# A change to a kernel

A Trainium2 kernel in raw Bass. Each change is traced through the code before it is run; then its result is given, and at the end why.

## The inputs

From the reference program:

~~~python
kernel_name = 'mk_cond_resid_d2_seqx_r4_108ae1'
~~~

The reference program's inputs, by name, type and shape:

~~~text
x: float32 [8, 256, 1024]
condB_coeff: float32 [8]
itok_B_6_15: int32 [8]
mask_Bx4096x4096_ik1: int32 [8, 1024, 1024]
L0_cond_W: float32 [1024, 1024]
L0_cond_b: float32 [1024]
L1_cond_base_weight: float32 [1024, 1024]
L1_cond_base_bias: float32 [1024]
L1_cond_lora_A_w: float32 [32, 16, 1024]
L1_cond_lora_B_w: float32 [32, 1024, 16]
~~~

## The kernel

This version passes the check below. Parts that the changes do not touch are left out, as marked.

~~~python
from contextlib import ExitStack
import concourse.bass as bass
from concourse import mybir
F32 = mybir.dt.float32
F32R = mybir.dt.float32r
I32 = mybir.dt.int32
ALU = mybir.AluOpType
ACT = mybir.ActivationFunctionType
P = 128
Q = 32
HALF = 512
def two_layer_kernel(nc, x, coeff, ids, mask, W0, b0, W1, b1, lora_a, lora_b, out):
    NB, S, D = x.shape
    NL, R, _ = lora_a.shape
    KT = D // P
    TG = HALF // P
    ST = S // P
    NS = NB * KT
    MS = 4
    WS = 3
    W0S = 3
    W1S = 3
    assert (NB, S, D, R) == (8, 256, 1024, 16) and NB * R == P
    Z0, L1B, HB, TB = 0, 4, 6, (5, 7)
    units = [("w0", 0, 0, 0), ("w0", 0, 1, 1), ("x", 0, 0, 2), ("x", 0, 1, 6), ("x", 1, 0, 3), ("x", 1, 1, 7),
             ("w0", 1, 0, 0), ("w0", 1, 1, 1), ("w1", 0, 0, 2), ("w1", 0, 1, 3), ("w0", 2, 0, TB[0]), ("w0", 2, 1, TB[1])]
    for n in range(1, KT):
        if 1 < n < KT - 1:
            units += [("w0", n + 1, h, TB[h]) for h in range(2)]
        if n in (4, 5):
            units.append(("b", 0, n - 4, TB[1]))
        units += [("w1", n, h, TB[h]) for h in range(2)]
        if n == 2:
            units += [("a", 0, 0, HB), ("a", 0, 1, TB[0])]
    WR = R + D + R
    EDGES = (0, 352, 696, D + R)
    ZB = ((0, 2, 3), (1, 6, 7))
    number = {u[:3]: n for n, u in enumerate(units)}
    def w1_place(c):
        return c if c < 3 else (c - 3) % 2
    def w1_last(c):
        return c - 3 if c < 5 else c - 2
    def copied(u):
        return sum(v[0] == "w0" for v in units[:u + 1])
    def parted(u):
        return sum(v[0] in ("w1", "a", "b") for v in units[:u + 1])
    def x_split(b, g):
        return 4 + 2 * (b - 1) + 2 - g
    def first_split(st, g):
        return 2 * st + g + 1
    def first_lo_split(st, g):
        return 2 * g + st + 1
    def l1_bank(n):
        if n < KT:
            return TB[0] if n == 0 else L1B
        return L1B + n % 2
    def z_cut(b, j):
        g = j if b % 2 == 0 else 2 - j
        lo, hi = EDGES[g], EDGES[g + 1]
        if b % 2 == 0:
            skip = R if j == 0 else 0
            return slice(lo, hi), slice(skip, hi - lo), slice(lo + skip - R, hi - R), slice(0, R)
        end = hi - R if j == 0 else hi
        return slice(R + lo, R + hi), slice(0, end - lo), slice(lo, end), slice(hi - lo - R, hi - lo)
    def sums_before(b):
        return 4 + 6 * (b - 1) if b else 0
    def moves_before(b):
        return 2 + 3 * (b - 1) if b else 0
    def stores_before(b):
        return 2 + 3 * (b - 1) if b else 0
    def h_hi_before(b):
        return 3 + 2 * (b - 1) if b else 0
    with ExitStack() as ctx:
        def sb(name, shape, dt=F32):
            return ctx.enter_context(nc.sbuf_tensor(name, shape, dt))
        def sem(name):
            return ctx.enter_context(nc.semaphore(name))
        w0t = sb("w0t", [P, KT, KT, P])
        w1hi = sb("w1hi", [P, KT, WR], F32R)
        w1lo = sb("w1lo", [P, KT, WR], F32R)
        whi = sb("whi", [P, WS, KT, P], F32R)
        wlo = sb("wlo", [P, WS, KT, P], F32R)
        wm = sb("wm", [P, MS, D])
        xraw_at = nc.sbuf_base
        xraw = sb("xraw", [P, S // Q, S])
        xrows = nc.alloc_sbuf_tensor_at("xrows", [P, ST, D], F32, offset=xraw_at)
        xt_at = nc.sbuf_base
        xt = sb("xt", [P, TG, S])
        zeros = nc.alloc_sbuf_tensor_at("zeros", [P, HALF], F32R, offset=xt_at)
        xhl_at = nc.sbuf_base
        xhl = sb("xhl", [P, 2, KT, 2 * S], F32R)
        w0raw = nc.alloc_sbuf_tensor_at("w0raw", [P, W0S, D], F32, offset=xhl_at + KT * 2 * S * 4)
        bsort = nc.alloc_sbuf_tensor_at("bsort", [P, KT, P], F32, offset=xhl_at + KT * 2 * S * 4 + W0S * D * 4)
        yhl = sb("yhl", [P, 2, 2 * S], F32R)
        ysum_at = nc.sbuf_base
        ysum = sb("ysum", [P, 2, S])
        b0row = nc.alloc_sbuf_tensor_at("b0row", [KT, P], F32, offset=ysum_at)
        zst_at = nc.sbuf_base
        zst = sb("zst", [P, ST, D])
        w1raw = [nc.alloc_sbuf_tensor_at(f"w1raw{s}", [P, KT, P], F32, offset=zst_at + s * 4096 if s < 2 else xt_at) for s in range(W1S)]
        braw = sb("braw", [P, D])
        bt_at = nc.sbuf_base
        bt = sb("bt", [P, D], F32R)
        araw = nc.alloc_sbuf_tensor_at("araw", [P, D], F32, offset=bt_at)
        ht = sb("ht", [P, S], F32R)
        at = sb("at", [P, KT, 2 * P], F32R)
        h_row = sb("h_row", [P, ST, R])
        bhl_at = nc.sbuf_base
        bhl = sb("bhl", [P, 2, D], F32R)
        b1raw = nc.alloc_sbuf_tensor_at("b1raw", [1, D], F32, offset=bhl_at)
        b1lo = nc.alloc_sbuf_tensor_at("b1lo", [1, D], F32R, offset=bhl_at)
        b1hi = nc.alloc_sbuf_tensor_at("b1hi", [1, D], F32R, offset=bhl_at + D * 4)
        ident = sb("ident", [P, P])
        b0col = sb("b0col", [P, KT])
# ... lines 115 to 119 left out
        ps = ctx.enter_context(nc.psum_tensor("ps", [P, 8, HALF], F32))
# ... lines 121 to 124 left out
        coeff_made = sem("coeff_made")
        b0_in = sem("b0_in")
        b1_in = sem("b1_in")
        x_in = sem("x_in")
        rows_in = [sem(f"rows_in{st}") for st in range(ST)]
        mask_in = [sem(f"mask_in{s}") for s in range(MS)]
        w0_in = [sem(f"w0_in{c}") for c in range(KT)]
        w1_in = [sem(f"w1_in{c}") for c in range(KT)]
        a_in = sem("a_in")
        b_in = sem("b_in")
        bias_moved = sem("bias_moved")
        bt_in = sem("bt_in")
        z_stored = [sem(f"z_stored{st}") for st in range(ST)]
        ident_set = sem("ident_set")
        consts_set = sem("consts_set")
        w0_eyed = sem("w0_eyed")
        w1_eyed = sem("w1_eyed")
        b0_turned = sem("b0_turned")
        b0_moved = sem("b0_moved")
        b_sorted = sem("b_sorted")
        unit_turned = sem("unit_turned")
        w0_copied = sem("w0_copied")
        parts_hi = sem("parts_hi")
        parts_lo = sem("parts_lo")
        bias_hi = sem("bias_hi")
        bias_lo = sem("bias_lo")
        x_turned = sem("x_turned")
        x_hi = sem("x_hi")
        x_lo = sem("x_lo")
        first_made = sem("first_made")
        first_hi = sem("first_hi")
        first_lo = sem("first_lo")
# ... lines 157 to 176 left out
        def part_views(u, part):
            kind, c, h, bank = units[u]
            src = ps[:, bank, :]
            if kind == "w1":
                return (w1hi, w1lo)[part][:, c, R + h * HALF:R + (h + 1) * HALF], src
            if kind == "a":
                dst = at[:, 4 * h:4 * h + 4, :].rearrange("p k (b two r) -> p k b two r", b=NB, two=2)
                return dst[:, :, :, part, :], src.rearrange("p (k b r) -> p k b r", k=4, b=NB)
            dst = bhl[:, part, :].rearrange("p (m o) -> p o m", o=KT)[:, 4 * h:4 * h + 4, :]
            return dst, src.rearrange("p (o m) -> p o m", o=4)
        @block.sync
        def _(sp):
            def load_mask(n):
                b, c = divmod(n, KT)
                s = n % MS
                if n >= MS:
                    sp.wait_ge(w_lo, n - MS + 1)
                src = mask[b].rearrange("(p k) o -> p k o", k=KT)[:, :, c * P:(c + 1) * P]
                dst = wm[:, s, :].bitcast(I32).rearrange("p (k o) -> p k o", k=KT)
                sp.dma_start(dst, src).then_inc(mask_in[s], 16)
            def load_x(b):
                if b == 1:
                    sp.wait_ge(unit_turned, number["x", 1, 1] + 1)
                else:
                    sp.wait_ge(x_turned, 2 * (b - 1))
                for a in range(4):
                    src = x[b, :, a * S:(a + 1) * S].rearrange("(n q) f -> q n f", q=Q)
                    sp.dma_start(xraw[a * Q:(a + 1) * Q, :, :], src).then_inc(x_in, 16)
            def load_w0(c):
                s = c % W0S
                if c >= W0S:
                    sp.wait_ge(unit_turned, number["w0", c - W0S, 1] + 1)
                sp.dma_start(w0raw[:, s, :], W0[c * P:(c + 1) * P, :]).then_inc(w0_in[c], 16)
            def load_w1(c):
                if c == 2:
                    sp.wait_ge(unit_turned, number["w0", 1, 0] + 1)
                elif c > 2:
                    sp.wait_ge(unit_turned, number["w1", w1_last(c), 1] + 1)
                src = W1.rearrange("(m p) k -> p m k", p=P)[:, :, c * P:(c + 1) * P]
                sp.dma_start(w1raw[w1_place(c)][:, :, :], src).then_inc(w1_in[c], 16)
            def read_names(adapters):
                return [sp.value_load(id_row[0:1, e:e + 1], min_val=0, max_val=NL - 1) for e in adapters]
            def load_a(adapters):
                for e in adapters:
                    src = lora_a[bass.ds(names[e], 1)].rearrange("e r d -> (e r) d")
                    sp.dma_start(araw[e * R:(e + 1) * R, :], src).then_inc(a_in, 16)
            def load_b(adapters):
                for e in adapters:
                    src = lora_b[bass.ds(names[e], 1)].rearrange("e (p o) r -> (e p) (o r)", p=P)
                    sp.dma_start(braw[:, e * P:(e + 1) * P], src).then_inc(b_in, 16)
            def move_bias():
                sp.wait_ge(consts_set, 3)
                sp.wait_ge(bias_hi, 1)
                sp.dma_start(bt[80:81, :].bitcast(F32), b1hi[:, :].bitcast(F32)).then_inc(bias_moved, 16)
                sp.wait_ge(bias_lo, 1)
                sp.dma_start(bt[81:82, :].bitcast(F32), b1lo[:, :].bitcast(F32)).then_inc(bias_moved, 16)
            def load_bt(b):
                if b == 0:
                    sp.wait_ge(parts_lo, parted(number["b", 0, 1]))
                else:
                    sp.wait_ge(z_done, sums_before(b))
                rows = slice(b * R, (b + 1) * R)
                for r in range(0, 80, R):
                    sp.dma_start(bt[r:r + R, :].bitcast(F32), bhl[rows, 0, :].bitcast(F32)).then_inc(bt_in, 16)
                sp.dma_start(bt[96:96 + R, :].bitcast(F32), bhl[rows, 1, :].bitcast(F32)).then_inc(bt_in, 16)
            def store_z(b, q):
                st = q // 2 if b == 0 else q // 3
                if q % 2 == 0:
                    sp.wait_ge(z_moved_act, moves_before(b) + q // 2 + 1)
                else:
                    sp.wait_ge(z_moved_dve, moves_before(b) + q // 2 + 1)
                cols = slice(q % 2 * HALF, (q % 2 + 1) * HALF) if b == 0 else z_cut(b, q % 3)[2]
                sp.dma_start(out[b, st * P:(st + 1) * P, cols], zst[:, st, cols]).then_inc(z_stored[st], 16)
            load_w0(0)
            load_mask(0)
            for st in range(ST):
                sp.dma_start(xrows[:, st, :], x[0, st * P:(st + 1) * P, :]).then_inc(rows_in[st], 16)
            sp.dma_start(b0row[:, :], b0.rearrange("(c p) -> c p", p=P)).then_inc(b0_in, 16)
            load_w0(1)
            load_mask(1)
            sp.wait_ge(ids_in, 16)
            names = read_names(range(0, 4))
            load_w1(0)
            load_w0(2)
            names += read_names(range(4, NB))
            load_w1(1)
            load_mask(2)
            load_w0(3)
            load_w1(2)
            load_a(range(0, 4))
            load_mask(3)
            load_a(range(4, NB))
            load_w0(4)
            sp.dma_start(b1raw[:, :], b1.rearrange("(e o) -> e o", e=1)).then_inc(b1_in, 16)
            for n in range(KT):
                if 0 < n < KT - 2:
                    load_w1(n + 2)
                load_mask(n + 4)
                if n + 5 < KT:
                    load_w0(n + 5)
                if n == 1:
                    move_bias()
                if n == 2:
# ... lines 280 to 284 left out
            for n in range(KT, NS):
# ... lines 286 to 288 left out
                if c == 0:
                    for q in range(4 if b == 1 else 6):
                        store_z(b - 1, q)
                    load_bt(b)
                if c == 1 and b < NB - 1:
                    load_x(b + 1)
            for q in range(6):
                store_z(NB - 1, q)
            for st in range(ST):
                sp.wait_ge(z_stored[st], 16 * stores_before(NB))
        @block.gpsimd
        def _(pool):
            def eye_w0(c):
                s = c % W0S
                pool.wait_ge(w0_in[c], 16)
                diag = w0raw[:, s, c * P:(c + 1) * P]
                nc.gpsimd.tensor_tensor(diag, diag, ident[:, :], ALU.add).then_inc(w0_eyed, 1)
            def eye_w1(c):
                pool.wait_ge(w1_in[c], 16)
                diag = w1raw[w1_place(c)][:, c, :]
                nc.gpsimd.tensor_tensor(diag, diag, ident[:, :], ALU.add).then_inc(w1_eyed, 1)
            def place_a(b):
                if b == 1:
                    pool.wait_ge(parts_lo, parted(number["a", 0, 1]))
                elif b >= 3:
                    pool.wait_ge(l2_done, KT * (b - 1))
                slot = 0 if b % 2 == 0 else R + D
                for part, row in enumerate((w1hi, w1lo)):
                    nc.gpsimd.tensor_copy(row[:, :, slot:slot + R],
                                          at[:, :, (2 * b + part) * R:(2 * b + part + 1) * R].bitcast(F32)).then_inc(a_placed, 1)
            nc.gpsimd.memset(zeros[:, :].bitcast(F32), 0.0).then_inc(consts_set, 1)
            nc.gpsimd.memset(ht[:, :].bitcast(F32), 1.0).then_inc(consts_set, 1)
            nc.gpsimd.memset(ident[:, :], 0.0).then_inc(ident_set, 1)
            pool.wait_ge(ident_set, 1)
            nc.gpsimd.affine_select(out=ident[:, :], in_=ident[:, :], compare_op=ALU.not_equal, fill=1.0, base=0,
                                    pattern=[[-1, P]], channel_multiplier=1).then_inc(ident_set, 1)
            pool.wait_ge(ident_set, 2)
            eye_w0(0)
            eye_w0(1)
            eye_w1(0)
            eye_w0(2)
            eye_w1(1)
            eye_w0(3)
            eye_w1(2)
            eye_w0(4)
            pool.wait_ge(b1_in, 16)
            nc.gpsimd.tensor_copy(b1hi[:, :], b1raw[:, :]).then_inc(bias_hi, 1)
            pool.wait_ge(bias_hi, 1)
            nc.gpsimd.tensor_tensor(b1lo[:, :], b1raw[:, :], b1hi[:, :].bitcast(F32), ALU.subtract).then_inc(bias_lo, 1)
            pool.wait_ge(unit_turned, number["a", 0, 1] + 1)
            nc.gpsimd.memset(bt[:, :].bitcast(F32), 0.0).then_inc(consts_set, 1)
            eye_w1(3)
            eye_w0(5)
            pool.wait_ge(b_in, 16 * NB)
            nc.gpsimd.tensor_copy(bsort[:, :, :].rearrange("p o (b r) -> p o b r", b=NB),
                                  braw[:, :].rearrange("p (b o r) -> p o b r", b=NB, o=KT)).then_inc(b_sorted, 1)
            eye_w0(6)
            eye_w1(4)
            eye_w0(7)
            eye_w1(5)
            eye_w1(6)
            eye_w1(7)
            place_a(1)
            place_a(2)
            pool.wait_ge(z_done, sums_before(1))
            nc.gpsimd.memset(ht[0:80, :].bitcast(F32), 0.0).then_inc(h_cleared, 1)
            for b in range(3, NB):
                place_a(b)
        @block.scalar
        def _(act):
            def copy_w0(c, h):
                u = number["w0", c, h]
                act.wait_ge(unit_turned, u + 1)
                nc.scalar.activation(w0t[:, c, 4 * h:4 * h + 4, :],
                                     ps[:, units[u][3], :].rearrange("p (t o) -> p t o", t=TG),
                                     ACT.Copy).then_inc(w0_copied, 1)
            def split_hi(kind, c, h):
                u = number[kind, c, h]
                act.wait_ge(unit_turned, u + 1)
                if kind == "b":
                    act.wait_ge(bias_moved, 32)
                dst, src = part_views(u, 0)
                nc.scalar.activation(dst, src, ACT.Copy).then_inc(parts_hi, 1)
            def chunk_hi(n):
                act.wait_ge(w_made, n + 1)
                if n >= WS:
                    act.wait_ge(l1_done, n - WS + 1)
                b = n // KT
                nc.scalar.activation(whi[:, n % WS, :, :], wm[:, n % MS, :].rearrange("p (k o) -> p k o", k=KT),
                                     ACT.Identity, bias=cs_minus[:, b:b + 1]).then_inc(w_hi, 1)
            def half_chunk_hi(n, g):
                if g == 0:
                    act.wait_ge(first_made, n + 1)
                else:
                    act.wait_ge(w_made, n + 1)
                k = slice(g * TG, (g + 1) * TG)
                op = nc.scalar.activation(whi[:, n, k, :], wm[:, n, g * HALF:(g + 1) * HALF].rearrange("p (k o) -> p k o", k=TG),
                                          ACT.Identity, bias=cs_minus[:, 0:1])
                if g == 0:
                    op.then_inc(first_hi, 1)
                else:
                    op.then_inc(w_hi, 1)
            def rows_hi(b, g):
                act.wait_ge(x_turned, 2 * (b - 1) + 2 - g)
                if b == 1 and g == 1:
                    act.wait_ge(unit_turned, max(number["w0", 5, 1], number["b", 0, 1]) + 1)
                elif b == 1:
                    act.wait_ge(unit_turned, number["w0", KT - 1, 1] + 1)
                if b >= 2:
                    act.wait_ge(l1_done, KT * (b - 1))
                nc.scalar.activation(xhl[:, b % 2, g * TG:(g + 1) * TG, 0:S], xt[:, :, :], ACT.Copy).then_inc(x_hi, 1)
            def first_rows_hi(st, g):
                u = number["x", st, g]
                act.wait_ge(unit_turned, u + 1)
                nc.scalar.activation(xhl[:, 0, g * TG:(g + 1) * TG, st * P:(st + 1) * P],
                                     ps[:, units[u][3], :].rearrange("p (k m) -> p k m", k=TG),
                                     ACT.Copy).then_inc(x_hi, 1)
            def half_y(n):
                act.wait_ge(l1_done, n + 1)
                if n == 0:
                    act.wait_ge(b0_moved, 1)
                if n >= 2:
                    act.wait_ge(y_lo, n - 1)
                nc.scalar.activation(ysum[:, n % 2, :], ps[:, l1_bank(n), S:2 * S], ACT.Identity,
                                     bias=b0col[:, n % KT:n % KT + 1]).then_inc(y_half, 1)
            def y_parts_hi(n):
                act.wait_ge(y_made, n + 1)
                if n >= 2:
                    act.wait_ge(l2_done, n - 1)
                nc.scalar.activation(yhl[:, n % 2, 0:S], ysum[:, n % 2, :], ACT.Copy).then_inc(y_hi, 1)
            def first_h_parts_hi():
                act.wait_ge(h_done, 1)
                act.wait_ge(consts_set, 2)
                nc.scalar.activation(ht[0:2 * R, :], ps[0:2 * R, HB, 0:S], ACT.Copy).then_inc(h_hi, 1)
                nc.scalar.activation(ht[64:64 + R, :], ps[0:R, HB, S:2 * S], ACT.Copy).then_inc(h_hi, 1)
                act.wait_ge(h_hi, 1)
                nc.scalar.activation(ht[96:96 + R, :], ht[0:R, :].bitcast(F32), ACT.Copy).then_inc(h_hi, 1)
            def move_h(b):
                act.wait_ge(h_done, b + 1)
                if b >= 2:
                    act.wait_ge(h_turned, b - 1)
                cut = z_cut(b, 0)[3]
                nc.scalar.activation(h_row[:, :, :], ps[:, ZB[0][0]:ZB[1][0] + 1, cut],
                                     ACT.Copy).then_inc(h_moved, 1)
            def h_parts_hi(b):
                act.wait_ge(h_turned, b)
                act.wait_ge(h_cleared, 1)
                act.wait_ge(z_done, sums_before(b))
                nc.scalar.activation(ht[0:R, :], ps[0:R, l1_bank(KT * b + 9), 0:S], ACT.Copy).then_inc(h_hi, 1)
                act.wait_ge(h_hi, h_hi_before(b) + 1)
                nc.scalar.activation(ht[96:96 + R, :], ht[0:R, :].bitcast(F32), ACT.Copy).then_inc(h_hi, 1)
            def first_move_z(st):
                act.wait_ge(z_done, 2 * st + 1)
                nc.scalar.activation(zst[:, st, 0:HALF], ps[:, Z0 + 2 * st, :], ACT.Copy).then_inc(z_moved_act, 1)
            def move_z(b, q):
                st, j = divmod(q, 3)
                act.wait_ge(z_done, sums_before(b) + q + 1)
                act.wait_ge(z_stored[st], 16 * stores_before(b))
                _, cut, cols, _ = z_cut(b, j)
                nc.scalar.activation(zst[:, st, cols], ps[:, ZB[st][j], cut], ACT.Copy).then_inc(z_moved_act, 1)
# ... lines 449 to 451 left out
            copy_w0(0, 1)
            act.wait_ge(coeff_made, 2)
            half_chunk_hi(0, 0)
            first_rows_hi(0, 0)
# ... lines 456 to 459 left out
            copy_w0(1, 0)
            copy_w0(1, 1)
            half_chunk_hi(1, 0)
            half_chunk_hi(1, 1)
            half_y(0)
            y_parts_hi(0)
            split_hi("w1", 0, 0)
            split_hi("w1", 0, 1)
            for n in range(1, KT):
                if n + 1 < KT:
                    copy_w0(n + 1, 0)
                    copy_w0(n + 1, 1)
                if n == 3:
                    y_parts_hi(2)
                half_y(n)
                if n in (4, 5):
                    split_hi("b", 0, n - 4)
                chunk_hi(n + 1)
                if n != 2:
# ... lines 479 to 513 left out
        def _(dve):
            def split_lo(kind, c, h):
                u = number[kind, c, h]
                dve.wait_ge(parts_hi, parted(u))
                hi, src = part_views(u, 0)
                lo, _ = part_views(u, 1)
                nc.vector.tensor_tensor(lo, src, hi.bitcast(F32), ALU.subtract).then_inc(parts_lo, 1)
            def turn_rows(b, g):
                dve.wait_ge(x_in, 64 * b)
                dve.wait_ge(x_lo, x_split(b, g) - 1)
                if b == 1:
                    dve.wait_ge(unit_turned, number["w1", 2, 1] + 1)
                nc.vector.transpose(xt[:, :, :].rearrange("p t (n q) -> p n t q", q=Q),
                                    xraw[:, :, :].rearrange("p n (i k) -> p n k i", k=KT)[:, :, g * TG:(g + 1) * TG, :]).then_inc(x_turned, 1)
            def rows_lo(b, g):
                dve.wait_ge(x_hi, x_split(b, g))
                k = slice(g * TG, (g + 1) * TG)
                nc.vector.tensor_tensor(xhl[:, b % 2, k, S:2 * S], xt[:, :, :], xhl[:, b % 2, k, 0:S].bitcast(F32),
                                        ALU.subtract).then_inc(x_lo, 1)
            def first_rows_lo(st, g):
                u = number["x", st, g]
                dve.wait_ge(x_hi, first_split(st, g))
                k = slice(g * TG, (g + 1) * TG)
                nc.vector.tensor_tensor(xhl[:, 0, k, S + st * P:S + (st + 1) * P],
                                        ps[:, units[u][3], :].rearrange("p (k m) -> p k m", k=TG),
                                        xhl[:, 0, k, st * P:(st + 1) * P].bitcast(F32), ALU.subtract).then_inc(x_lo, 1)
            def make_w(n):
                b, c = divmod(n, KT)
                dve.wait_ge(mask_in[n % MS], 16 * (n // MS + 1))
                if b == 0:
                    dve.wait_ge(w0_copied, 2 * (c + 1))
                chunk = wm[:, n % MS, :]
                nc.vector.scalar_tensor_tensor(chunk, chunk.bitcast(I32), cs_twice[:, b:b + 1], w0t[:, c, :, :].rearrange("p k o -> p (k o)"),
                                               ALU.mult, ALU.add).then_inc(w_made, 1)
            def chunk_lo(n):
                dve.wait_ge(w_hi, n + 1)
                s = n % WS
                b = n // KT
                nc.vector.scalar_tensor_tensor(wlo[:, s, :, :], wm[:, n % MS, :].rearrange("p (k o) -> p k o", k=KT),
                                               cs_minus[:, b:b + 1], whi[:, s, :, :].bitcast(F32),
                                               ALU.add, ALU.subtract).then_inc(w_lo, 1)
            def half_make_w(n, g):
                dve.wait_ge(mask_in[n], 16)
                dve.wait_ge(w0_copied, 2 * n + g + 1)
                half = wm[:, n, g * HALF:(g + 1) * HALF]
                op = nc.vector.scalar_tensor_tensor(half, half.bitcast(I32), cs_twice[:, 0:1],
                                                    w0t[:, n, g * TG:(g + 1) * TG, :].rearrange("p k o -> p (k o)"), ALU.mult, ALU.add)
                if g == 0:
                    op.then_inc(first_made, 1)
                else:
                    op.then_inc(w_made, 1)
            def half_chunk_lo(n, g):
                if g == 0:
                    dve.wait_ge(first_hi, n + 1)
                else:
                    dve.wait_ge(w_hi, n + 1)
                k = slice(g * TG, (g + 1) * TG)
                op = nc.vector.scalar_tensor_tensor(wlo[:, n, k, :], wm[:, n, g * HALF:(g + 1) * HALF].rearrange("p (k o) -> p k o", k=TG),
                                                    cs_minus[:, 0:1], whi[:, n, k, :].bitcast(F32), ALU.add, ALU.subtract)
                if g == 0:
                    op.then_inc(first_lo, 1)
                else:
                    op.then_inc(w_lo, 1)
            def make_y(n):
                dve.wait_ge(y_half, n + 1)
                row = ysum[:, n % 2, :]
                nc.vector.tensor_tensor(row, ps[:, l1_bank(n), 0:S], row, ALU.add).then_inc(y_made, 1)
            def y_parts_lo(n):
                dve.wait_ge(y_hi, n + 1)
                nc.vector.tensor_tensor(yhl[:, n % 2, S:2 * S], ysum[:, n % 2, :], yhl[:, n % 2, 0:S].bitcast(F32),
                                        ALU.subtract).then_inc(y_lo, 1)
            def first_h_parts_lo():
                dve.wait_ge(h_hi, 2)
                nc.vector.tensor_tensor(ht[32:32 + 2 * R, :], ps[0:2 * R, HB, 0:S], ht[0:2 * R, :].bitcast(F32),
                                        ALU.subtract).then_inc(h_lo, 1)
            def h_parts_lo(b):
                dve.wait_ge(h_hi, h_hi_before(b) + 1)
                nc.vector.tensor_tensor(ht[32:32 + R, :], ps[0:R, l1_bank(KT * b + 9), 0:S], ht[0:R, :].bitcast(F32),
                                        ALU.subtract).then_inc(h_lo, 1)
            def first_move_z(st):
                dve.wait_ge(z_done, 2 * st + 2)
                nc.vector.tensor_copy(zst[:, st, HALF:], ps[:, Z0 + 2 * st + 1, :]).then_inc(z_moved_dve, 1)
            def move_z(b, q):
                st, j = divmod(q, 3)
                dve.wait_ge(z_done, sums_before(b) + q + 1)
                dve.wait_ge(z_stored[st], 16 * stores_before(b))
                _, cut, cols, _ = z_cut(b, j)
                nc.vector.tensor_copy(zst[:, st, cols], ps[:, ZB[st][j], cut]).then_inc(z_moved_dve, 1)
            dve.wait_ge(coeff_in, 16)
            dve.wait_ge(consts_set, 2)
            nc.vector.tensor_scalar(cs_rows[:, :], ht[0:NB, 0:P].bitcast(F32), cs_col[:, 0:1], None, ALU.mult).then_inc(coeff_spread, 1)
            dve.wait_ge(coeff_turned, 1)
            nc.vector.tensor_scalar(cs_twice[:, :], ps[:, L1B, 0:NB], 2.0, None, ALU.mult).then_inc(coeff_made, 1)
            nc.vector.tensor_scalar(cs_minus[:, :], ps[:, L1B, 0:NB], -1.0, None, ALU.mult).then_inc(coeff_made, 1)
            dve.wait_ge(coeff_made, 2)
            half_make_w(0, 0)
            half_make_w(0, 1)
            half_chunk_lo(0, 0)
            first_rows_lo(0, 0)
            half_chunk_lo(0, 1)
            first_rows_lo(1, 0)
            first_rows_lo(0, 1)
            first_rows_lo(1, 1)
            half_make_w(1, 0)
            half_make_w(1, 1)
            half_chunk_lo(1, 0)
            half_chunk_lo(1, 1)
            dve.wait_ge(b0_turned, 1)
            nc.vector.tensor_copy(b0col[:, :], ps[:, L1B, 0:KT]).then_inc(b0_moved, 1)
            make_y(0)
            y_parts_lo(0)
            split_lo("w1", 0, 0)
            split_lo("w1", 0, 1)
            for n in range(1, KT):
                make_w(n + 1)
                if n == 3:
                    y_parts_lo(2)
                if n == KT - 1:
                    rows_lo(1, 0)
                make_y(n)
                if n in (4, 5):
                    split_lo("b", 0, n - 4)
                chunk_lo(n + 1)
                if n != 2:
# ... lines 638 to 677 left out
        def _(pe):
            def turn_unit(kind, c, h):
                u = number[kind, c, h]
                bank = units[u][3]
                before = [v for v in range(u) if units[v][3] == bank]
                if u == number["w0", 2, 0]:
                    pe.wait_ge(y_made, 1)
                if before and units[before[-1]][0] == "x":
                    pe.wait_ge(x_lo, first_lo_split(*units[before[-1]][1:3]))
                elif before and units[before[-1]][0] == "w0":
                    pe.wait_ge(w0_copied, copied(before[-1]))
                elif before:
                    pe.wait_ge(parts_lo, parted(before[-1]))
                if kind == "w0":
                    pe.wait_ge(w0_eyed, c + 1)
                    raw = w0raw[:, c % W0S, :].rearrange("p (j k) -> p k j", k=KT)
                    cut = [raw[:, 4 * h + m, :] for m in range(4)]
                elif kind == "w1":
                    pe.wait_ge(w1_eyed, c + 1)
                    cut = [w1raw[w1_place(c)][:, 4 * h + m, :] for m in range(4)]
                elif kind == "x":
                    pe.wait_ge(rows_in[c], 16)
                    raw = xrows[:, c, :].rearrange("p (j k) -> p k j", k=KT)
                    cut = [raw[:, 4 * h + m, :] for m in range(4)]
                elif kind == "a":
                    pe.wait_ge(a_in, 16 * NB)
                    cut = [araw[:, (4 * h + m) * P:(4 * h + m + 1) * P] for m in range(4)]
                else:
                    pe.wait_ge(b_sorted, 1)
                    cut = [bsort[:, 4 * h + m, :] for m in range(4)]
                for m in range(4):
                    op = nc.tensor.transpose(ps[:, bank, m * P:(m + 1) * P], cut[m], ident[:, :])
                op.then_inc(unit_turned, 1)
            def layer1(n, ks):
                b, c = divmod(n, KT)
                bank = l1_bank(n)
                s = n % WS
                if ks[0] == 0:
                    if n < 2:
                        pe.wait_ge(first_lo, n + 1)
                    else:
                        pe.wait_ge(w_lo, n + 1)
                    if n == 1:
                        pe.wait_ge(b0_moved, 1)
                    elif 0 < n <= KT:
                        pe.wait_ge(y_made, n)
                    elif n > KT:
                        pe.wait_ge(y_made, n - 1)
                    if n == KT + 1:
                        pe.wait_ge(parts_lo, parted(number["w1", KT - 1, 0]))
                    if c == 0 and b > 0:
                        pe.wait_ge(x_lo, x_split(b, 0))
                for k in ks:
                    if n < 2 and k == TG:
                        pe.wait_ge(w_lo, n + 1)
                    if n == 0 and k % TG == 0:
                        pe.wait_ge(x_lo, first_lo_split(ST - 1, k // TG))
                    nc.tensor.matmul(ps[:, bank, :], whi[:, s, k, :], xhl[:, b % 2, k, :],
                                     start=(k == 0), stop=False, skip_group_check=True)
                    op = nc.tensor.matmul(ps[:, bank, 0:S], wlo[:, s, k, :], xhl[:, b % 2, k, 0:S],
                                          start=False, stop=(k == KT - 1), skip_group_check=True)
                if ks[-1] == KT - 1:
                    op.then_inc(l1_done, 1)
            def adapter_h(n):
                b, c = divmod(n, KT)
                if n == 0:
                    pe.wait_ge(parts_lo, parted(number["a", 0, 1]))
                pe.wait_ge(y_lo, n + 1)
                op = nc.tensor.matmul(ps[:, HB, :], at[:, c, b * 2 * R:b * 2 * R + P], yhl[:, n % 2, :],
                                      start=(c == 0), stop=(c == KT - 1))
                if n < 2:
                    op.then_inc(l2_done, 1)
                if c == KT - 1:
                    op.then_inc(h_done, 1)
            def first_layer2(c, st, oh):
                j = 2 * st + oh
                if j == 0:
                    pe.wait_ge(parts_lo, parted(number["w1", c, 1]))
                    pe.wait_ge(y_lo, c + 1)
                hi = yhl[:, c % 2, st * P:(st + 1) * P]
# ... lines 758 to 787 left out
            def turn_h(b):
                pe.wait_ge(h_moved, b)
                for st in range(ST):
                    op = nc.tensor.transpose(ps[0:R, l1_bank(KT * b + 9), st * P:(st + 1) * P], h_row[:, st, :], ident[:, :])
                op.then_inc(h_turned, 1)
            def first_finish(st, oh):
                if st == 0 and oh == 0:
                    pe.wait_ge(h_hi, 3)
                    pe.wait_ge(h_lo, 1)
                    pe.wait_ge(bt_in, 96)
                    pe.wait_ge(bias_moved, 32)
                nc.tensor.matmul(ps[:, Z0 + 2 * st + oh, :], ht[:, st * P:(st + 1) * P],
                                 bt[:, oh * HALF:(oh + 1) * HALF], start=False, stop=True).then_inc(z_done, 1)
            def finish(b, st, j):
                if st == 0 and j == 0:
                    pe.wait_ge(h_hi, h_hi_before(b + 1))
                    pe.wait_ge(h_lo, b + 1)
                    pe.wait_ge(bt_in, 96 * (b + 1))
                _, cut, cols, _ = z_cut(b, j)
                nc.tensor.matmul(ps[:, ZB[st][j], cut], ht[:, st * P:(st + 1) * P], bt[:, cols],
                                 start=False, stop=True, skip_group_check=True).then_inc(z_done, 1)
            def idle_products(count):
                for _ in range(count):
                    nc.tensor.matmul(ps[:, TB[0], :], zeros[:, 0:P], zeros[:, :], start=True, stop=True)
            pe.wait_ge(consts_set, 1)
            idle_products(5)
            pe.wait_ge(ident_set, 2)
            turn_unit("w0", 0, 0)
            turn_unit("w0", 0, 1)
            pe.wait_ge(coeff_spread, 1)
            nc.tensor.transpose(ps[:, L1B, 0:NB], cs_rows[:, :], ident[0:NB, 0:NB]).then_inc(coeff_turned, 1)
            idle_products(2)
            turn_unit("x", 0, 0)
            turn_unit("x", 0, 1)
            idle_products(2)
            turn_unit("x", 1, 0)
            turn_unit("x", 1, 1)
            pe.wait_ge(b0_in, 16)
            pe.wait_ge(coeff_made, 2)
            nc.tensor.transpose(ps[:, L1B, 0:KT], b0row[:, :], ident[0:KT, 0:KT]).then_inc(b0_turned, 1)
            idle_products(3)
            turn_unit("w0", 1, 0)
            turn_unit("w0", 1, 1)
            layer1(0, range(0, 8))
            for n in range(1, KT + 1):
                if n == 1:
                    layer1(n, range(0, 2))
                    turn_unit("w1", 0, 0)
                    turn_unit("w1", 0, 1)
                    layer1(n, range(2, 4))
                    turn_unit("w0", n + 1, 0)
                    layer1(n, range(4, 6))
                    turn_unit("w0", n + 1, 1)
                    layer1(n, range(6, 8))
                elif n + 1 < KT:
                    layer1(n, range(0, 2))
                    turn_unit("w0", n + 1, 0)
                    layer1(n, range(2, 4))
                    turn_unit("w0", n + 1, 1)
                    if n == 3:
                        adapter_h(0)
                        adapter_h(1)
                    layer1(n, range(4, 6))
                    layer1(n, range(6, 8))
                else:
                    for k in range(0, KT, 2):
                        layer1(n, range(k, k + 2))
                m = n - 1
                if n in (4, 5):
                    turn_unit("b", 0, n - 4)
                if m >= 2:
                    adapter_h(m)
# ... lines 860 to 903 left out
_INS = ["x", "condB_coeff", "itok_B_6_15", "mask_Bx4096x4096_ik1", "L0_cond_W", "L0_cond_b",
        "L1_cond_base_weight", "L1_cond_base_bias", "L1_cond_lora_A_w", "L1_cond_lora_B_w"]
_OUTS = [((8, 256, 1024), "float32")]
def kernel(**inputs):
# ... lines 908 to 913 left out
    for name in _INS:
        a = _np.ascontiguousarray(inputs[name])
        arrays[f"in_{name}_dram"] = a
        args.append(nc.dram_tensor(f"in_{name}_dram", a.shape, _mybir.dt.from_np(a.dtype), kind="ExternalInput").ap())
    for i, (shape, dtype) in enumerate(_OUTS):
        dt = _mybir.dt.from_np(_np.dtype(dtype))
        args.append(nc.dram_tensor(f"out_{i}_dram", shape, dt, kind="ExternalOutput").ap())
# ... lines 921 to 925 left out
~~~

## The check

Each version is built for the chip and then run in the instruction-level simulator with its race detector on. The run must end, and the outputs must be finite and agree with the reference within bounds. A version can fail by a data race, a semaphore race, a deadlock, NaN or inf, wrong values, a read of memory that it has not written, or a refusal by the build. The simulator fills memory that was never written with NaN and refuses most reads of bytes that still belong to an earlier tile.

## Change 1, to the kernel above

~~~diff
--- before.py
+++ after.py
@@ -19,13 +19,14 @@
     MS = 4
     WS = 3
     W0S = 3
+    W0D = range(5, KT)
     W1S = 3
     assert (NB, S, D, R) == (8, 256, 1024, 16) and NB * R == P
     Z0, L1B, HB, TB = 0, 4, 6, (5, 7)
     units = [("w0", 0, 0, 0), ("w0", 0, 1, 1), ("x", 0, 0, 2), ("x", 0, 1, 6), ("x", 1, 0, 3), ("x", 1, 1, 7),
              ("w0", 1, 0, 0), ("w0", 1, 1, 1), ("w1", 0, 0, 2), ("w1", 0, 1, 3), ("w0", 2, 0, TB[0]), ("w0", 2, 1, TB[1])]
     for n in range(1, KT):
-        if 1 < n < KT - 1:
+        if 1 < n < W0D.start - 1:
             units += [("w0", n + 1, h, TB[h]) for h in range(2)]
         if n in (4, 5):
             units.append(("b", 0, n - 4, TB[1]))
@@ -91,6 +92,7 @@
         xhl = sb("xhl", [P, 2, KT, 2 * S], F32R)
         w0raw = nc.alloc_sbuf_tensor_at("w0raw", [P, W0S, D], F32, offset=xhl_at + KT * 2 * S * 4)
         bsort = nc.alloc_sbuf_tensor_at("bsort", [P, KT, P], F32, offset=xhl_at + KT * 2 * S * 4 + W0S * D * 4)
+        w0diag = {c: nc.alloc_sbuf_tensor_at(f"w0diag{c}", [P, TG, S + Q], F32, offset=xhl_at + KT * 2 * S * 4 + c % W0S * D * 4 + c % 2 * P * 4) for c in W0D}
         yhl = sb("yhl", [P, 2, 2 * S], F32R)
         ysum_at = nc.sbuf_base
         ysum = sb("ysum", [P, 2, S])
@@ -144,6 +146,7 @@
         b_sorted = sem("b_sorted")
         unit_turned = sem("unit_turned")
         w0_copied = sem("w0_copied")
+        w0_by_dve = sem("w0_by_dve")
         parts_hi = sem("parts_hi")
         parts_lo = sem("parts_lo")
         bias_hi = sem("bias_hi")
@@ -202,11 +205,25 @@
                 for a in range(4):
                     src = x[b, :, a * S:(a + 1) * S].rearrange("(n q) f -> q n f", q=Q)
                     sp.dma_start(xraw[a * Q:(a + 1) * Q, :, :], src).then_inc(x_in, 16)
+            def load_rows(st):
+                sp.dma_start(xrows[:, st, :], x[0, st * P:(st + 1) * P, :]).then_inc(rows_in[st], 16)
+            def load_b0():
+                sp.dma_start(b0row[:, :], b0.rearrange("(c p) -> c p", p=P)).then_inc(b0_in, 16)
+            def load_b1():
+                sp.dma_start(b1raw[:, :], b1.rearrange("(e o) -> e o", e=1)).then_inc(b1_in, 16)
             def load_w0(c):
                 s = c % W0S
-                if c >= W0S:
+                if c - W0S in W0D:
+                    sp.wait_ge(w0_by_dve, c - W0S - W0D.start + 1)
+                elif c >= W0S:
                     sp.wait_ge(unit_turned, number["w0", c - W0S, 1] + 1)
-                sp.dma_start(w0raw[:, s, :], W0[c * P:(c + 1) * P, :]).then_inc(w0_in[c], 16)
+                if c in W0D:
+                    for a in range(4):
+                        src = W0[c * P:(c + 1) * P, a * S:(a + 1) * S].rearrange("(n q) f -> q n f", q=Q)
+                        dst = w0raw[a * Q:(a + 1) * Q, s, :].rearrange("p (n f) -> p n f", n=4)
+                        sp.dma_start(dst, src).then_inc(w0_in[c], 16)
+                else:
+                    sp.dma_start(w0raw[:, s, :], W0[c * P:(c + 1) * P, :]).then_inc(w0_in[c], 16)
             def load_w1(c):
                 if c == 2:
                     sp.wait_ge(unit_turned, number["w0", 1, 0] + 1)
@@ -249,9 +266,9 @@
                 sp.dma_start(out[b, st * P:(st + 1) * P, cols], zst[:, st, cols]).then_inc(z_stored[st], 16)
             load_w0(0)
             load_mask(0)
-            for st in range(ST):
-                sp.dma_start(xrows[:, st, :], x[0, st * P:(st + 1) * P, :]).then_inc(rows_in[st], 16)
-            sp.dma_start(b0row[:, :], b0.rearrange("(c p) -> c p", p=P)).then_inc(b0_in, 16)
+            load_rows(0)
+            load_rows(1)
+            load_b0()
             load_w0(1)
             load_mask(1)
             sp.wait_ge(ids_in, 16)
@@ -267,7 +284,7 @@
             load_mask(3)
             load_a(range(4, NB))
             load_w0(4)
-            sp.dma_start(b1raw[:, :], b1.rearrange("(e o) -> e o", e=1)).then_inc(b1_in, 16)
+            load_b1()
             for n in range(KT):
                 if 0 < n < KT - 2:
                     load_w1(n + 2)
@@ -300,13 +317,31 @@
         def _(pool):
             def eye_w0(c):
                 s = c % W0S
-                pool.wait_ge(w0_in[c], 16)
-                diag = w0raw[:, s, c * P:(c + 1) * P]
-                nc.gpsimd.tensor_tensor(diag, diag, ident[:, :], ALU.add).then_inc(w0_eyed, 1)
+                if c in W0D:
+                    pool.wait_ge(w0_in[c], 64)
+                    diag = w0diag[c][:, :, 0:Q]
+                    eye = ident[:, c // 2 * Q:(c // 2 + 1) * Q].unsqueeze(1).broadcast_to([P, 4, Q])
+                    nc.gpsimd.tensor_tensor(diag, diag, eye, ALU.add).then_inc(w0_eyed, 1)
+                else:
+                    pool.wait_ge(w0_in[c], 16)
+                    diag = w0raw[:, s, c * P:(c + 1) * P]
+                    nc.gpsimd.tensor_tensor(diag, diag, ident[:, :], ALU.add).then_inc(w0_eyed, 1)
             def eye_w1(c):
                 pool.wait_ge(w1_in[c], 16)
                 diag = w1raw[w1_place(c)][:, c, :]
                 nc.gpsimd.tensor_tensor(diag, diag, ident[:, :], ALU.add).then_inc(w1_eyed, 1)
+            def bias_parts():
+                pool.wait_ge(b1_in, 16)
+                nc.gpsimd.tensor_copy(b1hi[:, :], b1raw[:, :]).then_inc(bias_hi, 1)
+                pool.wait_ge(bias_hi, 1)
+                nc.gpsimd.tensor_tensor(b1lo[:, :], b1raw[:, :], b1hi[:, :].bitcast(F32), ALU.subtract).then_inc(bias_lo, 1)
+            def clear_bt():
+                pool.wait_ge(unit_turned, number["a", 0, 1] + 1)
+                nc.gpsimd.memset(bt[:, :].bitcast(F32), 0.0).then_inc(consts_set, 1)
+            def sort_b():
+                pool.wait_ge(b_in, 16 * NB)
+                nc.gpsimd.tensor_copy(bsort[:, :, :].rearrange("p o (b r) -> p o b r", b=NB),
+                                      braw[:, :].rearrange("p (b o r) -> p o b r", b=NB, o=KT)).then_inc(b_sorted, 1)
             def place_a(b):
                 if b == 1:
                     pool.wait_ge(parts_lo, parted(number["a", 0, 1]))
@@ -331,17 +366,11 @@
             eye_w0(3)
             eye_w1(2)
             eye_w0(4)
-            pool.wait_ge(b1_in, 16)
-            nc.gpsimd.tensor_copy(b1hi[:, :], b1raw[:, :]).then_inc(bias_hi, 1)
-            pool.wait_ge(bias_hi, 1)
-            nc.gpsimd.tensor_tensor(b1lo[:, :], b1raw[:, :], b1hi[:, :].bitcast(F32), ALU.subtract).then_inc(bias_lo, 1)
-            pool.wait_ge(unit_turned, number["a", 0, 1] + 1)
-            nc.gpsimd.memset(bt[:, :].bitcast(F32), 0.0).then_inc(consts_set, 1)
+            bias_parts()
+            clear_bt()
             eye_w1(3)
             eye_w0(5)
-            pool.wait_ge(b_in, 16 * NB)
-            nc.gpsimd.tensor_copy(bsort[:, :, :].rearrange("p o (b r) -> p o b r", b=NB),
-                                  braw[:, :].rearrange("p (b o r) -> p o b r", b=NB, o=KT)).then_inc(b_sorted, 1)
+            sort_b()
             eye_w0(6)
             eye_w1(4)
             eye_w0(7)
@@ -391,9 +420,13 @@
             def rows_hi(b, g):
                 act.wait_ge(x_turned, 2 * (b - 1) + 2 - g)
                 if b == 1 and g == 1:
-                    act.wait_ge(unit_turned, max(number["w0", 5, 1], number["b", 0, 1]) + 1)
-                elif b == 1:
-                    act.wait_ge(unit_turned, number["w0", KT - 1, 1] + 1)
+                    act.wait_ge(unit_turned, number["b", 0, 1] + 1)
+                if b == 1:
+                    for c in (5,) if g == 1 else (6, 7):
+                        if c in W0D:
+                            act.wait_ge(w0_by_dve, c - W0D.start + 1)
+                        else:
+                            act.wait_ge(unit_turned, number["w0", c, 1] + 1)
                 if b >= 2:
                     act.wait_ge(l1_done, KT * (b - 1))
                 nc.scalar.activation(xhl[:, b % 2, g * TG:(g + 1) * TG, 0:S], xt[:, :, :], ACT.Copy).then_inc(x_hi, 1)
@@ -466,7 +499,7 @@
             split_hi("w1", 0, 0)
             split_hi("w1", 0, 1)
             for n in range(1, KT):
-                if n + 1 < KT:
+                if n + 1 < W0D.start:
                     copy_w0(n + 1, 0)
                     copy_w0(n + 1, 1)
                 if n == 3:
@@ -537,10 +570,16 @@
                 nc.vector.tensor_tensor(xhl[:, 0, k, S + st * P:S + (st + 1) * P],
                                         ps[:, units[u][3], :].rearrange("p (k m) -> p k m", k=TG),
                                         xhl[:, 0, k, st * P:(st + 1) * P].bitcast(F32), ALU.subtract).then_inc(x_lo, 1)
+            def turn_w0(c):
+                dve.wait_ge(w0_eyed, c + 1)
+                nc.vector.transpose(w0t[:, c, :, :].rearrange("p k (n q) -> p n k q", q=Q),
+                                    w0raw[:, c % W0S, :].rearrange("p (n i k) -> p n k i", n=4, k=KT)).then_inc(w0_by_dve, 1)
             def make_w(n):
                 b, c = divmod(n, KT)
                 dve.wait_ge(mask_in[n % MS], 16 * (n // MS + 1))
-                if b == 0:
+                if b == 0 and c in W0D:
+                    dve.wait_ge(w0_by_dve, c - W0D.start + 1)
+                elif b == 0:
                     dve.wait_ge(w0_copied, 2 * (c + 1))
                 chunk = wm[:, n % MS, :]
                 nc.vector.scalar_tensor_tensor(chunk, chunk.bitcast(I32), cs_twice[:, b:b + 1], w0t[:, c, :, :].rearrange("p k o -> p (k o)"),
@@ -574,6 +613,9 @@
                     op.then_inc(first_lo, 1)
                 else:
                     op.then_inc(w_lo, 1)
+            def move_b0():
+                dve.wait_ge(b0_turned, 1)
+                nc.vector.tensor_copy(b0col[:, :], ps[:, L1B, 0:KT]).then_inc(b0_moved, 1)
             def make_y(n):
                 dve.wait_ge(y_half, n + 1)
                 row = ysum[:, n % 2, :]
@@ -618,13 +660,14 @@
             half_make_w(1, 1)
             half_chunk_lo(1, 0)
             half_chunk_lo(1, 1)
-            dve.wait_ge(b0_turned, 1)
-            nc.vector.tensor_copy(b0col[:, :], ps[:, L1B, 0:KT]).then_inc(b0_moved, 1)
+            move_b0()
             make_y(0)
             y_parts_lo(0)
             split_lo("w1", 0, 0)
             split_lo("w1", 0, 1)
             for n in range(1, KT):
+                if n + 1 in W0D:
+                    turn_w0(n + 1)
                 make_w(n + 1)
                 if n == 3:
                     y_parts_lo(2)
@@ -806,6 +849,10 @@
                 _, cut, cols, _ = z_cut(b, j)
                 nc.tensor.matmul(ps[:, ZB[st][j], cut], ht[:, st * P:(st + 1) * P], bt[:, cols],
                                  start=False, stop=True, skip_group_check=True).then_inc(z_done, 1)
+            def turn_b0():
+                pe.wait_ge(b0_in, 16)
+                pe.wait_ge(coeff_made, 2)
+                nc.tensor.transpose(ps[:, L1B, 0:KT], b0row[:, :], ident[0:KT, 0:KT]).then_inc(b0_turned, 1)
             def idle_products(count):
                 for _ in range(count):
                     nc.tensor.matmul(ps[:, TB[0], :], zeros[:, 0:P], zeros[:, :], start=True, stop=True)
@@ -822,9 +869,7 @@
             idle_products(2)
             turn_unit("x", 1, 0)
             turn_unit("x", 1, 1)
-            pe.wait_ge(b0_in, 16)
-            pe.wait_ge(coeff_made, 2)
-            nc.tensor.transpose(ps[:, L1B, 0:KT], b0row[:, :], ident[0:KT, 0:KT]).then_inc(b0_turned, 1)
+            turn_b0()
             idle_products(3)
             turn_unit("w0", 1, 0)
             turn_unit("w0", 1, 1)
@@ -839,11 +884,13 @@
                     layer1(n, range(4, 6))
                     turn_unit("w0", n + 1, 1)
                     layer1(n, range(6, 8))
-                elif n + 1 < KT:
+                elif n < KT:
                     layer1(n, range(0, 2))
-                    turn_unit("w0", n + 1, 0)
+                    if n + 1 < W0D.start:
+                        turn_unit("w0", n + 1, 0)
                     layer1(n, range(2, 4))
-                    turn_unit("w0", n + 1, 1)
+                    if n + 1 < W0D.start:
+                        turn_unit("w0", n + 1, 1)
                     if n == 3:
                         adapter_h(0)
                         adapter_h(1)
~~~

### Trace

1. Hunks in order.
 - `W0D = range(5, KT)` is {5,6,7}. The units loop adds `w0` n+1 only for 1 < n < 4.
 - `w0diag[c]` is a set of new alias views [128, 4, 288] over the `w0raw` slots.
 - `w0_by_dve` is a new semaphore.
 - `load_rows`, `load_b0`, `load_b1`, `bias_parts`, `clear_bt`, `sort_b`, `move_b0` and `turn_b0` wrap old lines, called in the old places.
 - `load_w0` uses four DMAs for c in `W0D`, each adding 16 to `w0_in[c]`.
 - `eye_w0` gets a `w0diag` branch.
 - `rows_hi(1, g)` waits on `w0_by_dve`.
 - The ACT loop's `copy_w0` stops at c = 4.
 - DVE gains `turn_w0`, and `make_w` waits on it.
 - The PE loop stops turning `w0` after c = 4 and takes n = 7 into the middle branch.

2. Numbers. `units` holds `w0` 0 and 1 (early), 2, then 3 (n=2) and 4 (n=3). Does any printed line still ask for `number["w0", 5..7, h]`? In `load_w0`, c = 5, 6, 7 ask for `number["w0", c - W0S, 1]`, that is 2, 3, 4, all present; `c - W0S in W0D` would need c ≥ 8 and never holds. `rows_hi` tests `if c in W0D` first. `copy_w0(n + 1, ...)` runs for n = 1, 2, 3, so c = 2, 3, 4. No KeyError in the printed lines.

3. PE order against `units`. At n=2 and n=3 PE turns `w0` 3 and 4 as before; at n=4 the next printed unit is `("b",0,0)`, matching the list, which goes b then w1. n=7 formerly ran `layer1` in four pairs of k; the middle branch runs the same four pairs. `turn_unit` recomputes `before` and `copied`: `b` 0 in bank 7 now follows `w1` (3,1) and waits `parts_lo`, which DVE raises after waiting `parts_hi`. Both readers of the bank are thus done. `parted` counts no `w0`, so those totals stand. `w0_copied` reaches 10, and `make_w(4)` asks 10.

4. The data layout. PE gave `w0t[j, c, k, o] = W0[c*128+o, j*8+k]`. The DMA puts `W0[c*128+n*32+q, a*256+f]` at partition a*32+q, free n*256+f. `turn_w0` reads it with f = i*8+k as (n, k, i) and transposes 32×32 blocks between q and i; output partition a*32+i holds o = n*32+q. So `w0t[a*32+i, c, k, n*32+q] = W0[c*128+n*32+q, a*256+i*8+k]`, and j*8+k = a*256+i*8+k. The same matrix results.

5. Transpose legality. The Trainium skill's VectorE page says its transpose works on 32×32 blocks, which is what is wanted here. The operand shapes are [128, 4, 8, 32] fp32 on both sides, SBUF to SBUF. The innermost 32 is i with step 8 on input and q with step 1 on output: the form and dtype of `turn_rows`, which has [128, 8, 4, 32]. Partitions are dim 0 only.

6. The identity. Row r = c*128+n*32+q needs +1 at column r. That column has a = c//2 and f = (c%2)*128+n*32+q, so partition (c//2)*32+q, free n*288+(c%2)*128+q. `w0diag[c]` starts at slot + `c % 2 * P * 4` bytes = 128 elements when c is odd, with a row of S+Q = 288 per n. The added `ident[p, c//2*32 + q]` is 1 only for p = c//2*32+q. For c=5 columns 64:96 serve, for c=6 and 7 columns 96:128. The largest element touched is 128+3*288+31 = 1023, inside the slot. All four n receive it through the broadcast.

7. Does the view run into a neighbour? Its declared size is 4608 bytes, so for c=5 it ends at 8192+512+4608 = 13312, over part of `bsort`, but below the 16384 of `xhl`'s second half. Only `[:, :, 0:Q]` is accessed, so `bsort` bytes are never touched. The bytes it reads were written by the four DMAs under `w0raw`, at the same addresses, and `pool.wait_ge(w0_in[c], 64)` takes the full 4×16, which is the total the DMA page demands. All four 32-partition groups are loaded. The GpSimd operands are all in SBUF, [128,4,32], with a zero-step input dim for `eye`.

8. Slot reuse. `load_w0(5)` overwrites slot 2 after `w0` (2,1) was turned; 6 slot 0 after `w0` 3; 7 slot 1 after `w0` 4. PE was the last reader, after the pool's add through `w0_eyed`. `turn_w0(c)` waits `w0_eyed` c+1: 6, 7, 8, from a pool that issues them in order, each after its own DMA wait. Pool's write and DVE's read are ordered.

9. `w0t[:, c]` has no earlier writer for c ≥ 5. `make_w` waits `w0_by_dve` ≥ c-4: 1, 2, 3 at n = 4, 5, 6. The VectorE page warns that a same-engine read after write is not safe without a wait; this wait supplies it. Later batches follow on the same engine behind it.

10. Overwriting by `xhl[:, 1]`. Each k row is 2048 bytes. g=1 covers bytes 8192 to 16383, slot 2 (c=5) and `bsort`; the waits are `b` (0,1) turned and `w0_by_dve` 1. g=0 covers bytes 0 to 8191, slots 0 and 1 (c=6, 7); the waits are `w0_by_dve` 2 and 3. Slot 2 is the 8192 to 12287 range, so the split is right. `rows_lo` follows through `x_hi`.

11. Deadlock? DVE at n=4 waits `w0_eyed` 6, behind `clear_bt`, which needs `a` (0,1) turned. That unit waits on `w1` (2,0) parts, which DVE makes around n=2; the exact place is left out. The old `make_w(5)` at the same DVE position already needed eye 5 through PE and ACT, so the new wait asks for less. The same holds for 6 (behind `sort_b`) and 7 (behind `eye_w1(4)`). `load_w0(7)` needs `w0` 4 turned at PE n=3, ahead of the DVE wait at n=6.

12. `rows_hi(1,0)` on ACT now waits for DVE's `turn_w0(7)`, first in DVE's n=6, where it used to wait for PE. Its call site is left out. The old signal followed `layer1(6, ...)`, which needs `chunk_lo(6)` in DVE's n=5; only a few left-out DVE steps lie between. Also `turn_rows(1,0)` on DVE must precede it and `rows_lo(1,0)` stands at n=7, so a cycle is not visible, though those lines cannot be checked here.

13. Weighing. No printed line leaves an access unordered or a value misplaced. The riskiest new access is ACT's write of `xhl[:, 1]` over the `w0raw` slots that DVE still reads, closed by `act.wait_ge(w0_by_dve, c - W0D.start + 1)`. The remaining doubt is the left-out call sites and the build's view of the strided alias. The forecast is a pass.

Verdict before the run: it passes the check (chance of passing: 88 in 100).

### Result

The version read memory that it had not written, or went out of bounds.

~~~text
RuntimeError: Attempt to read data for sbuf tensor w0diag5_53 (id: 19) accessed memory that's potentially conflicting with
  - w0raw_51 (line 93, 
~~~

## Trying a fix

The message, cut after "(line 93,", refuses a read of `w0diag5` because its bytes conflict with `w0raw`. For c = 5, four DMAs fill slot 2 through `w0raw`; `eye_w0(5)` waits for 64 and then reads those bytes through `w0diag[c]`, a separate tensor that no DMA wrote. The wait orders the bytes, but they still belong to `w0raw`, so step 7's appeal to equal addresses fails. The added `w0diag` line set this off. The same slip awaits c = 6 and 7, and `turn_w0` reading through `w0raw` what Pool wrote through `w0diag`. Load, add and transpose need one tensor. The strided view can therefore be cut from `w0raw`.

~~~diff
--- before.py
+++ after.py
@@ -93,5 +93,4 @@
         w0raw = nc.alloc_sbuf_tensor_at("w0raw", [P, W0S, D], F32, offset=xhl_at + KT * 2 * S * 4)
         bsort = nc.alloc_sbuf_tensor_at("bsort", [P, KT, P], F32, offset=xhl_at + KT * 2 * S * 4 + W0S * D * 4)
-        w0diag = {c: nc.alloc_sbuf_tensor_at(f"w0diag{c}", [P, TG, S + Q], F32, offset=xhl_at + KT * 2 * S * 4 + c % W0S * D * 4 + c % 2 * P * 4) for c in W0D}
         yhl = sb("yhl", [P, 2, 2 * S], F32R)
         ysum_at = nc.sbuf_base
@@ -320,5 +319,8 @@
                 if c in W0D:
                     pool.wait_ge(w0_in[c], 64)
-                    diag = w0diag[c][:, :, 0:Q]
+                    lead = S if s else 0
+                    start = s * D + c % 2 * P - lead
+                    flat = w0raw[:, :, :].rearrange("p s d -> p (s d)")
+                    diag = flat[:, start:start + TG * (S + Q)].rearrange("p (n f) -> p n f", n=TG)[:, :, lead:lead + Q]
                     eye = ident[:, c // 2 * Q:(c // 2 + 1) * Q].unsqueeze(1).broadcast_to([P, 4, Q])
                     nc.gpsimd.tensor_tensor(diag, diag, eye, ALU.add).then_inc(w0_eyed, 1)
~~~

All accesses of the slots for c = 5 to 7 now go through `w0raw`. The 1152-element windows are 1920:3072, 0:1152 and 896:2048, all inside the 3072 columns; after `lead`, blocks begin at 2176, 0 and 1152 and step by 288, as before. No semaphore count changes. The risks are the chained view and a second fault hidden by the early stop, such as an ordering in the left-out lines. A pass is likely. Chance of passing: 86 in 100.

The patched version passed the check.

The pass confirms that the diagonal cut from `w0raw` meets no refusal, and that nothing the first stop hid fails the check; the patched version was not run on a chip. It only quiets the check: Pool adds the same values at the same addresses after the same waits. Nothing is given up. `eye_w0` could instead take four slices of `w0raw`, one add each; that was not run.

## Why change 1 failed

The deciding rule comes from the check's own text: the simulator refuses most reads of bytes that still belong to an earlier tile. Here ownership goes by the allocation that wrote the bytes, not by address. Before the change the diagonal was a slice of `w0raw` itself, the name that the DMA wrote.

Only the checker objects. The addresses agree, and after `pool.wait_ge(w0_in[c], 64)` the data of all four DMAs has landed, by the Trainium skill's page on DMA. The chip was not run.

The trace in hindsight. Step 7 went wrong. It set down the deciding fact, "The bytes it reads were written by the four DMAs under `w0raw`, at the same addresses", and closed on address and semaphore alone. It assumed that equal addresses make a read legal under any name.

The printed code showed the difference. Aliases such as `xrows`, `bsort` and `araw` are each written under their own name before they are read; among the printed aliases, `w0diag` is the only one whose first access is a read. Step 13 left "the build's view of the strided alias" as a vague doubt, and named the ACT write over the slots as the riskiest access instead.

The arithmetic in steps 6 and 7 recounts correctly: 1023 as the last element, and 13312 as the end of the view for c = 5, which reaches past 12288 into `bsort`. The patched version keeps the addresses of step 6 and passes, so the layout was not at fault. That `turn_w0` would have met the same refusal was not run alone.

To carry over. When a change adds an `alloc_sbuf_tensor_at` alias over a live buffer, check that each read, through the alias or through the older name, takes bytes last written under the same name. If a read takes what another name wrote, this simulator refuses it in most cases even with right addresses and waits, while slices of one allocation passed.
